# A change to a kernel

A Trainium2 kernel in raw Bass. Each change is traced through the code before it is run; then its result is given, and at the end why.

## The inputs

The reference program's inputs, by name, type and shape:

~~~text
dense_ctx: float32 [2048, 16]
ids: int32 [2048, 39]
tbl_0: float32 [1250, 16]
tbl_1: float32 [1250, 16]
tbl_2: float32 [125000, 16]
tbl_3: float32 [125000, 16]
tbl_4: float32 [12500, 16]
tbl_5: float32 [125000, 16]
tbl_6: float32 [125000, 16]
tbl_7: float32 [125000, 16]
tbl_8: float32 [1250, 16]
tbl_9: float32 [12500, 16]
tbl_10: float32 [12500, 16]
tbl_11: float32 [12500, 16]
tbl_12: float32 [12500, 16]
tbl_13: float32 [12500, 16]
tbl_14: float32 [1000, 16]
tbl_15: float32 [1000, 16]
tbl_16: float32 [125000, 16]
tbl_17: float32 [12500, 16]
tbl_18: float32 [1000, 16]
tbl_19: float32 [1000, 16]
tbl_20: float32 [1250, 16]
tbl_21: float32 [12500, 16]
tbl_22: float32 [1250, 16]
tbl_23: float32 [12500, 16]
tbl_24: float32 [12500, 16]
tbl_25: float32 [1250, 16]
tbl_26: float32 [125000, 16]
tbl_27: float32 [125000, 16]
tbl_28: float32 [1250, 16]
tbl_29: float32 [1250, 16]
tbl_30: float32 [12500, 16]
tbl_31: float32 [12500, 16]
tbl_32: float32 [12500, 16]
tbl_33: float32 [125000, 16]
tbl_34: float32 [125000, 16]
tbl_35: float32 [1250, 16]
tbl_36: float32 [125000, 16]
tbl_37: float32 [1250, 16]
tbl_38: float32 [1250, 16]
W_top1: float32 [272, 512]
b_top1: float32 [512]
W_top2: float32 [512, 256]
b_top2: float32 [256]
W_top3: float32 [256, 1]
L0_rec_w0: float32 [39, 39, 128]
L0_rec_w1: float32 [39, 64, 128]
L0_rec_w2: float32 [39, 64, 128]
L0_rec_b0: float32 [128]
L0_rec_b1: float32 [128]
L0_rec_b2: float32 [128]
~~~

## The kernel

This version passes the check below. Lines that stand in the diff are not repeated here, as marked.

~~~python
import concourse.bass as bass
from concourse import mybir
from contextlib import ExitStack
F32 = mybir.dt.float32
F32R = mybir.dt.float32r
I32 = mybir.dt.int32
ALU = mybir.AluOpType
ACT = mybir.ActivationFunctionType
BATCH, NF, D, S, K1 = 2048, 39, 16, 128, 64
DENSE, H1, H2 = 16, 512, 256
TB = 128
TILES = BATCH // TB
DC = 4
CPT = D // DC
N = DC * TB
R2 = 2 * NF
NO = 3
R0 = NO * NF
# ... lines 19 to 49 stand in the diff
            return ctx.enter_context(nc.sbuf_tensor(name, shape, dt))
        def pb(name, shape):
            return ctx.enter_context(nc.psum_tensor(name, shape, F32))
        def sem(name):
            return ctx.enter_context(nc.semaphore(name))
        ids_sb = sb("ids_sb", [TB, TILES, NF], I32)
        idx = sb("idx", [TB, NF], I32)
# ... lines 57 to 119 stand in the diff
        m2_read = sem("m2_read")
# ... lines 121 to 154 stand in the diff
            for layer in range(3):
                pool.memset(direct[:, layer], 0.0).then_inc(folds, 3)
            pool.memset(ident[:, :], 0.0).then_inc(idx_ready, 1)
            pool.wait_ge(idx_ready, 1)
            pool.affine_select(out=ident[:, :], in_=ident[:, :], compare_op=ALU.not_equal, fill=1.0, base=0,
                               pattern=[[-1, 128]], channel_multiplier=1).then_inc(idx_ready, 1)
            pool.wait_ge(ids_in, 16)
            def settle():
                pool.sem_inc(settled, 1)
            def pick_ids(T):
                settle()
                pool.tensor_copy(idx[:, :], ids_sb[:, bass.ds(T, 1), :].rearrange("p a f -> p (a f)"))\
                    .then_inc(idx_ready, 1)
                pool.wait_ge(idx_ready, T + 3)
                settle()
            def gather(f):
                pool.indirect_dma_start(emb[:, f, :], None, tables[f],
                                        bass.IndirectOffsetOnAxis(ap=idx[:, f:f + 1], axis=0)).then_inc(gathered, 16)
            def split_emb(T):
                pool.wait_ge(gathered, (T + 1) * (16 * NF))
                settle()
                src = emb[:, :, :].rearrange("p f d -> p d f")
                pool.tensor_copy(emb2[:, :, 0, :].bitcast(F32R), src).then_inc(high_done, 1)
                pool.wait_ge(high_done, T + 1)
                pool.tensor_tensor(emb2[:, :, 1, :].bitcast(F32R), src, emb2[:, :, 0, :], ALU.subtract)\
                    .then_inc(emb2_ready, 1)
            def fold(n, layer, T, q):
                rows, col = {0: (slice(0, K1), 0), 1: (slice(K1, S), 0), 2: (slice(0, S), 1)}[layer]
                pool.wait_ge(z_read, Z_CREDIT + n + 1)
                r = direct[rows, layer]
                h = half[rows]
                f = feat[rows, col, bass.ds(T * TB, TB)]
                pool.tensor_tensor(h, r[:, 0:2], r[:, 2:4], ALU.add).then_inc(folds, 1)
                pool.wait_ge(folds, FOLD_CREDIT + 3 * n + 1)
                settle()
                if q == 0:
                    pool.tensor_tensor(f, h[:, 0], h[:, 1], ALU.add).then_inc(folds, 2)
                else:
                    pool.tensor_tensor(f, f, h[:, 0], ALU.add).then_inc(folds, 1)
                    pool.wait_ge(folds, FOLD_CREDIT + 3 * n + 2)
                    settle()
                    pool.tensor_tensor(f, f, h[:, 1], ALU.add).then_inc(folds, 1)
                pool.wait_ge(folds, FOLD_CREDIT + 3 * n + 3)
                settle()
            pick_ids(0)
# ... lines 200 to 298 stand in the diff
                        act.wait_ge(m1_ready, 4 * s + m + 1)
                        if s >= 2:
                            act.wait_ge(m2_ready, 2 * (s - 1))
                        act.activation(h1[:, s % 2, m, :], xb_ps[:, m // 2, m % 2, :], ACT.Relu,
                                       bias=bt1[:, m:m + 1]).then_inc(m1_read, 1)
                if 1 <= s <= BATCH // N:
                    for m in range(H2 // 128):
                        act.wait_ge(m2_ready, 2 * (s - 1) + m + 1)
                        if s >= 3:
                            act.wait_ge(m3_ready, s - 2)
                        act.activation(h2[:, (s - 1) % 2, m, :], z_ps[:, m, :], ACT.Relu,
                                       bias=bt2[:, m:m + 1]).then_inc(m2_read, 1)
                if s >= 2:
                    act.wait_ge(m3_ready, s - 1)
# ... lines 313 to 479 stand in the diff
                    for m in range(H1 // 128):
                        if s:
                            pe.wait_ge(m1_read, 4 * (s - 1) + m + 1)
                        o_ = xb_ps[:, m // 2, m % 2, :]
                        for t in range(2):
                            pe.matmul(o_, wt1[:, t, m * 128:(m + 1) * 128], feat[:, t, cols], start=t == 0, stop=False)
                        if s == 0 and m == 0:
                            pe.wait_ge(dense_in, 16)
                        pe.matmul(o_, wt1d[:, m * 128:(m + 1) * 128], dense[:, cols], start=False, stop=True)\
                            .then_inc(m1_ready, 1)
                if 1 <= s <= BATCH // N:
                    pe.wait_ge(m1_read, 4 * s)
                    for m in range(H2 // 128):
                        if s >= 2:
                            pe.wait_ge(m2_read, 2 * (s - 2) + m + 1)
                        for t in range(H1 // 128):
                            i = pe.matmul(z_ps[:, m, :], wt2[:, t, m * 128:(m + 1) * 128], h1[:, (s - 1) % 2, t, :],
                                          start=t == 0, stop=t == H1 // 128 - 1)
                        i.then_inc(m2_ready, 1)
                if s >= 2:
                    pe.wait_ge(m2_read, 2 * (s - 1))
                    if s >= 3:
                        pe.wait_ge(m3_read, s - 2)
                    for t in range(H2 // 128):
                        i = pe.matmul(aux_ps[0:1, :], wt3[:, t:t + 1], h2[:, (s - 2) % 2, t, :],
                                      start=t == 0, stop=t == H2 // 128 - 1)
                    i.then_inc(m3_ready, 1)
def kernel(**inputs):
    import numpy as np
# ... lines 509 to 541 stand in the diff
        "dense": np.ascontiguousarray(a["dense_ctx"].T),
        "wt1": a["W_top1"], "bt1": np.ascontiguousarray(a["b_top1"].reshape(H1 // 128, 128).T),
# ... lines 544 to 555 stand in the diff
~~~

## The check

Each version is built for the chip and then run in the instruction-level simulator with its race detector on. The run must end, and the outputs must be finite and agree with the reference within bounds. A version can fail by a data race, a semaphore race, a deadlock, NaN or inf, wrong values, a read of memory that it has not written, or a refusal by the build. The simulator fills memory that was never written with NaN and refuses most reads of bytes that still belong to an earlier tile. The race detector takes semaphore waits and drains, with what follows from them, as order. Queue order serves between TensorE's matmuls and transposes, except in the row-tile case below; on another engine it does not order a compute instruction's write after an earlier compute instruction's read, whatever the distance. It also counts as data races, when nothing orders them, two engines on one PSUM bank and 32-partition quadrant, reads included; two matmuls from different row tiles of one tiling mode into one bank and quadrant; and two Pool instructions in which different Q7 cores both read or both write the same 16 partitions, the cores being counted from each operand's start partition. A wait on an engine's compute instruction covers its earlier compute instructions. Most reads of SBUF or PSUM bytes last written under another tensor's name are refused, padding included.

## Change 1, to the kernel above

~~~diff
--- before.py
+++ after.py
@@ -19,31 +19,36 @@
 T0 = 7
 LAST0 = 2 * NF
 T1 = 20
-P1, P0, P2 = 10, 4, 10
-STEPS = P1 + P0 + P2
-L1, L0, L2 = 0, P1, P1 + P0
-SPLIT = set()
+PAIRS = T1 // 2
+PRE = 4
+L1B, L2, STEPS = PAIRS - PRE, PAIRS, 2 * PAIRS
+SPLIT = {0, 1, 2, 4, 5, 6, 7, 8, 10, 11, 12, 13, 15, 16, 17, 18}
 SEL_AHEAD, COPY_AHEAD = 6, 4
-SEL_AHEAD0 = 2
+assert SEL_AHEAD - 2 == PRE == COPY_AHEAD
 RING = 4
-AUX_T, AUX_B = 2, 6
-COPY_T, COPY_B = 6, 9
-RELU0_AT = 17
+XSLOTS = PAIRS + PRE
+TRANSPOSE_AT, X2_AT = 0, 2
+SUM_AT = [3, 5, 7, 9, 11, 12, 14]
+SQUARE_LAG, CONTRACT_LAG = 2, 3
+RELU2_AT, RELU1_AT, RELU0_AT = 3, 9, 19
 SPL = sorted(SPLIT)
-NS = len(SPL)
-PLAIN = [k for k in range(STEPS) if k not in SPLIT and not L0 <= k < L2]
-SELS = P1 + P0
+PLAIN = [k for k in range(STEPS) if k not in SPLIT]
+NS, NS_PRE = len(SPL), sum(L1B <= k < L2 for k in SPL)
 CREDIT = 2
+FOLD_CREDIT = 9
 Z_CREDIT = 1
-FOLD_CREDIT = 9
-def step_no(c, k, last=False):
-    return P0 + STEPS * c + k - (P0 if last and k >= L2 else 0)
-def splits_to(c, k):
-    return NS * c + sum(1 for s in SPL if s <= k)
-def group_no(c, layer, last=False):
-    return 3 * c + {1: 1, 0: 2, 2: 2 if last else 3}[layer]
-PT = dict(step=STEPS * CPT, split=NS * CPT, group=3 * CPT, sel=SELS * CPT, copy=P1 * CPT, aux=2 * CPT)
-def build(nc, ids, tables, sel_d, w0a_d, w0b_d, w1_d, w2_d, b_d, dense_d, wt1_d, bt1_d, wt2_d, bt2_d, wt3_d, out):
+AUX = 1 + T0
+PER = dict(step=STEPS * CPT, split=NS * CPT, group=3 * CPT, sel=PAIRS * CPT, aux=AUX * CPT)
+def step_no(c, k, end=False):
+    return PRE + STEPS * c + k - (PRE if end and k >= L2 else 0)
+def splits_to(c, k, end=False):
+    return NS_PRE + NS * c + sum(s <= k for s in SPL) - (NS_PRE if end and k >= L2 else 0)
+def group_no(c, layer, skipped=0):
+    return 3 * c + {2: 0, 1: 1, 0: 2}[layer] - skipped
+def x_slot(chunk, p):
+    return PRE * (chunk % 2) + p if p < PRE else PRE + p
+def build(nc, ids, tables, sel0_d, sel1_d, inc_d, w0a_d, w0b_d, w1_d, w2_d, b_d, dense_d, wt1_d, bt1_d, wt2_d, bt2_d,
+          wt3_d, out):
     ctx = ExitStack()
     with ctx:
         def sb(name, shape, dt=F32):
@@ -57,63 +62,72 @@
         emb = sb("emb", [TB, NF, D])
         emb2 = sb("emb2", [TB, D, 2, NF])
         x2 = sb("x2", [R2, 2, N], F32R)
-        sel = sb("sel", [R2, T0 + 1 + T1, 128], F32R)
-        base = sb("base", [R0, N])
-        xb = sb("xb", [128, T1, N])
-        xk1 = sb("xk1", [128, N])
+        sel0 = sb("sel0", [R2, T0, R0], F32R)
+        sel1 = sb("sel1", [R2, T1, 128], F32R)
+        sq = sb("sq", [R0, 2, N])
+        xb = sb("xb", [128, XSLOTS, 2, N])
+        xk1 = sb("xk1", [128, 2, N])
         xk2 = sb("xk2", [128, N])
         P = sb("P", [128, RING, 2, N])
-        Ph = sb("Ph", [128, RING if NS else 1, 2, N if NS else 2], F32R)
-        Pl = sb("Pl", [128, RING if NS else 1, 2, N if NS else 2], F32R)
+        Ph = sb("Ph", [128, RING, 2, N], F32R)
+        Pl = sb("Pl", [128, RING, 2, N], F32R)
         w0 = sb("w0", [R0, T0, S])
         wp = sb("wp", [128, len(PLAIN), 2, S])
-        wh = sb("wh", [128, max(NS, 1), 2, S], F32R)
-        wl = sb("wl", [128, max(NS, 1), 2, S], F32R)
+        wh = sb("wh", [128, NS, 2, S], F32R)
+        wl = sb("wl", [128, NS, 2, S], F32R)
         bias = sb("bias", [S, 3])
         direct = sb("direct", [128, 3, DC, TB])
         half = sb("half", [128, 2, TB])
         feat = sb("feat", [128, 2, BATCH])
         ident = sb("ident", [128, 128])
-        wt1 = sb("wt1", [128, 2, H1])
-        wt1d = sb("wt1d", [DENSE, H1])
-        wt2 = sb("wt2", [128, H1 // 128, H2])
         wt3 = sb("wt3", [128, H2 // 128])
         bt1 = sb("bt1", [128, H1 // 128])
         bt2 = sb("bt2", [128, H2 // 128])
-        y_sb = sb("y_sb", [1, BATCH])
-        xflat = xb[:, :, :].rearrange("p t n -> p (t n)")
-        n_sel = (T0 + 1 + T1) * 128
-        sel_st = xflat[0:R2, 0:n_sel].rearrange("p (t m) -> p t m", m=128)
-        w0b_st = xflat[0:R0, n_sel:n_sel + T0 * S].rearrange("p (t m) -> p t m", m=S)
-        o = n_sel + T0 * S
-        w_st = xflat[:, o:o + max(NS, 1) * 2 * S].rearrange("p (q j m) -> p q j m", j=2, m=S)
-        h1 = xb[:, 0:8, :].rearrange("p (u m) n -> p u m n", u=2)
-        h2 = xb[:, 8:12, :].rearrange("p (u m) n -> p u m n", u=2)
-        dense = xb[0:DENSE, 12:16, :].rearrange("p t n -> p (t n)")
+        xflat = xb[:, :, :, :].rearrange("p q j n -> p (q j n)")
+        at = [0]
+        def stage(rows, a, b):
+            at[0] += a * b
+            return xflat[0:rows, at[0] - a * b:at[0]].rearrange("p (a b) -> p a b", b=b)
+        sel0_st, sel1_st, inc = stage(R2, T0, R0), stage(R2, T1, 128), stage(R0, T0, NF)
+        w0a_st, w0b_st = stage(R0, T0, S), stage(R0, T0, S)
+        w_st = stage(128, NS, 2 * S).rearrange("p q (j m) -> p q j m", j=2)
+        xt = xb[:, :, :, :].rearrange("p q j n -> p (q j) n")
+        wt1 = xt[:, 0:2, :]
+        wt1d = xt[0:DENSE, 2, :]
+        wt2 = xt[:, 3:5, :].rearrange("p a (b n) -> p (a b) n", n=H2)
+        h1 = xt[:, 8:16, :].rearrange("p (u m) n -> p u m n", u=2)
+        dense = xt[0:DENSE, 16:20, :].rearrange("p t n -> p (t n)")
+        h2 = xt[:, 20:24, :].rearrange("p (u m) n -> p u m n", u=2)
+        y_sb = xt[0:1, 24:28, :].rearrange("p t n -> p (t n)")
         xb_ps = pb("xb_ps", [128, 2, 2, N])
         z_ps = pb("z_ps", [128, 2, N])
+        z0_ps = pb("z0_ps", [128, N])
         aux_ps = pb("aux_ps", [128, N])
         ids_in = sem("ids_in")
         weights_in = sem("weights_in")
-        weights_act = sem("weights_act")
-        weights_ready = sem("weights_ready")
+        parts_made = sem("parts_made")
+        weights_made = sem("weights_made")
+        incident = sem("incident")
         idx_ready = sem("idx_ready")
         gathered = sem("gathered")
         high_done = sem("high_done")
         emb2_ready = sem("emb2_ready")
+        settled = sem("settled")
         aux_ready = sem("aux_ready")
-        aux_copied = sem("aux_copied")
+        aux_read = sem("aux_read")
         sel_ready = sem("sel_ready")
         xb_copied = sem("xb_copied")
         products = sem("products")
         rounded = sem("rounded")
         low_ready = sem("low_ready")
         steps_done = sem("steps_done")
+        squares_done = sem("squares_done")
         xk1_ready = sem("xk1_ready")
         xk2_ready = sem("xk2_ready")
         z_read = sem("z_read")
         folds = sem("folds")
         dense_in = sem("dense_in")
+        mlp_in = sem("mlp_in")
         m1_ready = sem("m1_ready")
         m1_read = sem("m1_read")
         m2_ready = sem("m2_ready")
@@ -121,34 +135,32 @@
         m3_ready = sem("m3_ready")
         m3_read = sem("m3_read")
         out_done = sem("out_done")
-        settled = sem("settled")
         block = ctx.enter_context(nc.Block())
-        w12 = {1: w1_d, 2: w2_d}
         def dram_pair(k):
-            layer, p = (1, k) if k < L0 else (2, k - L2)
-            return w12[layer][:, 2 * p:2 * p + 2, :]
-        n_loads = 4 + len(PLAIN) + NS + 6
+            if k >= L2:
+                return w2_d[:, 2 * (k - L2):2 * (k - L2) + 2, :]
+            p = (k + PRE) % PAIRS
+            return w1_d[:, 2 * p:2 * p + 2, :]
+        n_loads = 9 + STEPS
+        all_steps = TILES * PER["step"]
         @block.sync
         def _(sp):
             sp.dma_start(ids_sb[:, :, :], ids.rearrange("(t p) f -> p t f", p=TB)).then_inc(ids_in, 16)
-            sp.dma_start(sel_st, sel_d).then_inc(weights_in, 16)
-            sp.dma_start(w0[:, :, :], w0a_d).then_inc(weights_in, 16)
-            sp.dma_start(w0b_st, w0b_d).then_inc(weights_in, 16)
-            sp.dma_start(bias[:, :], b_d).then_inc(weights_in, 16)
+            for dst, src in ((w0a_st, w0a_d), (w0b_st, w0b_d), (inc, inc_d), (sel0_st, sel0_d), (sel1_st, sel1_d),
+                             (bias[:, :], b_d), (wt3[:, :], wt3_d), (bt1[:, :], bt1_d), (bt2[:, :], bt2_d)):
+                sp.dma_start(dst, src).then_inc(weights_in, 16)
             for q, k in enumerate(SPL):
                 sp.dma_start(w_st[:, q], dram_pair(k)).then_inc(weights_in, 16)
             for q, k in enumerate(PLAIN):
                 sp.dma_start(wp[:, q], dram_pair(k)).then_inc(weights_in, 16)
-            sp.dma_start(wt1[:, :, :], wt1_d[0:256, :].rearrange("(t p) n -> p t n", p=128)).then_inc(weights_in, 16)
-            sp.dma_start(wt1d[:, :], wt1_d[256:272, :]).then_inc(weights_in, 16)
-            sp.dma_start(wt2[:, :, :], wt2_d.rearrange("(t p) n -> p t n", p=128)).then_inc(weights_in, 16)
-            sp.dma_start(wt3[:, :], wt3_d).then_inc(weights_in, 16)
-            sp.dma_start(bt1[:, :], bt1_d).then_inc(weights_in, 16)
-            sp.dma_start(bt2[:, :], bt2_d).then_inc(weights_in, 16)
-            sp.wait_ge(products, CREDIT + TILES * PT["step"])
+            sp.wait_ge(products, CREDIT + PRE + all_steps - STEPS)
+            sp.dma_start(wt1, wt1_d[0:256, :].rearrange("(t p) n -> p t n", p=128)).then_inc(mlp_in, 16)
+            sp.dma_start(wt1d, wt1_d[256:272, :]).then_inc(mlp_in, 16)
+            sp.dma_start(wt2, wt2_d.rearrange("(t p) n -> p t n", p=128)).then_inc(mlp_in, 16)
+            sp.wait_ge(products, CREDIT + all_steps - (PAIRS - PRE - 2))
             sp.dma_start(dense, dense_d).then_inc(dense_in, 16)
             sp.wait_ge(m3_read, BATCH // N)
-            sp.dma_start(out.rearrange("(a n) o -> a (n o)", a=1), y_sb[:, :]).then_inc(out_done, 16)
+            sp.dma_start(out.rearrange("(a n) o -> a (n o)", a=1), y_sb).then_inc(out_done, 16)
             sp.wait_ge(out_done, 16)
         @block.gpsimd
         def _(pool):
@@ -200,99 +212,123 @@
             for f in range(NF):
                 gather(f)
             split_emb(0)
-            fold(0, 0, 0, 0)
-            def tile(T, last):
+            for g in range(2):
+                fold(g, 0, 0, g)
+            def tile(T, first=False, last=False):
                 if not last:
                     pool.wait_ge(emb2_ready, T + 1)
                     pick_ids(T + 1)
+                G = T * PER["group"] + 1
                 for c in range(CPT):
-                    end = last and c == CPT - 1
-                    G = T * PT["group"]
-                    fold(G + group_no(c, 1), 1, T, c)
-                    if not end:
-                        fold(G + group_no(c, 0), 0, T + (c + 1) // CPT, (c + 1) % CPT)
-                    if not last and c < 3:
-                        for f in range(13 * c, 13 * c + 13):
+                    skipped = int(last and c == CPT - 1)
+                    if not (first and c == 0):
+                        fold(G + group_no(c, 2, skipped), 2, T - (c == 0), (c - 1) % CPT)
+                    if not last and c < 2:
+                        for f in range(20 * c, min(20 * c + 20, NF)):
                             gather(f)
-                        pool.wait_ge(gathered, 16 * (NF * (T + 1) + 13 * (c + 1)))
-                    if not last and c == 2:
-                        pool.wait_ge(aux_ready, T * PT["aux"] + 2 * c + 3)
+                        pool.wait_ge(gathered, 16 * (NF * (T + 1) + min(20 * c + 20, NF)))
+                    fold(G + group_no(c, 1, skipped), 1, T, c)
+                    if not last and c == 1:
+                        pool.wait_ge(aux_ready, T * PER["aux"] + AUX * (c + 2) + 1)
                         split_emb(T + 1)
-                    fold(G + group_no(c, 2, end), 2, T, c)
-            with pool.Fori(0, TILES - 1) as T:
-                tile(T, False)
-            tile(TILES - 1, True)
+                    if not (last and c >= 2):
+                        fold(G + group_no(c, 0), 0, T + (c + 2) // CPT, (c + 2) % CPT)
+            tile(0, first=True)
+            with pool.Fori(1, TILES - 1) as T:
+                tile(T)
+            tile(TILES - 1, last=True)
+            fold(TILES * PER["group"] - 1, 2, TILES - 1, CPT - 1)
         @block.scalar
         def _(act):
             act.wait_ge(weights_in, 16 * n_loads)
-            act.activation(sel[:, :, :], sel_st, ACT.Copy).then_inc(weights_act, 1)
-            act.activation(y_sb[0:1, 0:1], bias[0:1, 0:1], ACT.Copy).then_inc(z_read, Z_CREDIT)
-            if NS:
-                act.activation(wh[:, :, :, :], w_st, ACT.Copy).then_inc(weights_act, 1)
-            def copy_aux(number, dst, rows):
+            act.activation(sel0[:, :, :], sel0_st, ACT.Copy).then_inc(parts_made, 1)
+            act.activation(sel1[:, :, :], sel1_st, ACT.Copy).then_inc(parts_made, 1)
+            act.activation(wh[:, :, :, :], w_st, ACT.Copy).then_inc(parts_made, 1)
+            act.activation(half[0:1, 0, 0:1], bias[0:1, 0:1], ACT.Copy).then_inc(z_read, Z_CREDIT)
+            def copy_x2(number, slot):
                 act.wait_ge(aux_ready, number + 1)
-                act.activation(dst, aux_ps[0:rows, :], ACT.Copy).then_inc(aux_copied, 1)
-            def copy_xb(T, c, p):
-                act.wait_ge(sel_ready, T * PT["sel"] + P0 + SELS * c + p + 1)
-                act.activation(xb[:, 2 * p:2 * p + 2, :], xb_ps[:, (P0 + SELS * c + p) % 2], ACT.Copy)\
-                    .then_inc(xb_copied, 1)
-            def relu(T, c, layer, last=False):
-                n = group_no(c, layer, last) if c >= 0 else 0
-                end = {1: L0, 0: L2, 2: STEPS}[layer] - 1
-                z = z_ps[:, n % 2]
-                act.wait_ge(steps_done, T * PT["step"] + step_no(c, end, last) + 1 if c >= 0 else P0)
+                act.activation(x2[:, slot, :], aux_ps[0:R2, :], ACT.Copy).then_inc(aux_read, 1)
+            def square(number, t):
+                rows = LAST0 if t == T0 - 1 else R0
+                act.wait_ge(aux_ready, number + 1)
+                act.activation(sq[0:rows, t % 2, :], aux_ps[0:rows, :], ACT.Square).then_inc(aux_read, 1)
+            def copy_xb(T, v, slot):
+                act.wait_ge(sel_ready, T * PER["sel"] + v + 1)
+                act.activation(xb[:, slot], xb_ps[:, v % 2], ACT.Copy).then_inc(xb_copied, 1)
+            def round_(T, s):
+                act.wait_ge(products, T * PER["step"] + s + 1 + CREDIT)
+                act.activation(Ph[:, s % RING], P[:, s % RING], ACT.Copy).then_inc(rounded, 1)
+            def relu(layer, chunk, n, before, z):
                 lo, hi = slice(0, K1), slice(K1, S)
                 b = bias[:, layer:layer + 1]
                 if layer < 2:
-                    xk, ready = ((xk1, xk1_ready), (xk2, xk2_ready))[layer]
+                    xk, ready = ((xk1[:, chunk % 2], xk1_ready), (xk2, xk2_ready))[layer]
                     act.activation(xk[lo, :], z[lo], ACT.Relu, bias=b[lo])
                     act.activation(xk[hi, :], z[lo], ACT.Relu, bias=b[lo]).then_inc(ready, 1)
                 rows_in = slice(0, S) if layer == 2 else hi
                 rows_out = (lo, hi, slice(0, S))[layer]
-                n = T * PT["group"] + n
-                if c >= 0:
-                    act.wait_ge(folds, FOLD_CREDIT + 3 * (n - (2 if layer == 0 or (last and layer == 2) else 3)) + 1)
-                else:
-                    act.wait_ge(folds, FOLD_CREDIT)
+                act.wait_ge(folds, FOLD_CREDIT + (3 * before + 1 if before is not None else 0))
                 act.activation(direct[rows_out, layer].rearrange("p d b -> p (d b)"), z[rows_in], ACT.Relu,
                                bias=b[rows_in]).then_inc(z_read, 1)
-            copy_aux(0, x2[:, 0, :], R2)
-            copy_aux(1, base[:, :], R0)
-            act.wait_ge(weights_ready, 1 + bool(NS))
-            for p in range(COPY_AHEAD):
-                copy_xb(0, 0, p)
-            relu(0, -1, 0)
-            def tile(T, last):
+            act.wait_ge(weights_made, 4)
+            for g in range(2):
+                copy_x2(AUX * g, g)
+                for t in range(T0):
+                    square(AUX * g + 1 + t, t)
+                for v in (0, 1) if g == 0 else range(2, PRE):
+                    copy_xb(0, v, v)
+                act.wait_ge(squares_done, g + 1)
+                relu(0, g, g, g - 1 if g else None, z0_ps)
+            for s in range(PRE):
+                if s < COPY_AHEAD:
+                    copy_xb(0, PRE + s, x_slot(0, PRE + s))
+                if L1B + s in SPLIT:
+                    round_(0, s)
+            def tile(T, first=False, last=False):
+                G = T * PER["group"] + 1
                 for c in range(CPT):
                     end = last and c == CPT - 1
+                    no0 = last and c >= 2
+                    skipped = int(end)
                     for k in range(STEPS):
-                        if end and L0 <= k < L2:
-                            continue
-                        if k + COPY_AHEAD < P1:
-                            p = k + COPY_AHEAD
-                            act.wait_ge(products, T * PT["step"] + step_no(c - 1, L2 + p) + 1 + CREDIT)
-                            copy_xb(T, c, p)
-                        if k + COPY_AHEAD >= STEPS and not end:
-                            p = k + COPY_AHEAD - STEPS
-                            act.wait_ge(products, T * PT["step"] + step_no(c, L2 + p) + 1 + CREDIT)
-                            copy_xb(T, c + 1, p)
-                        if k == COPY_T and not end:
-                            copy_aux(T * PT["aux"] + 2 * c + 2, x2[:, (c + 1) % 2, :], R2)
-                        if k == COPY_B and not end:
-                            copy_aux(T * PT["aux"] + 2 * c + 3, base[:, :], R0)
-                        if k in SPLIT:
-                            s = step_no(c, k, end)
-                            act.wait_ge(products, T * PT["step"] + s + 1 + CREDIT)
-                            act.activation(Ph[:, s % RING], P[:, s % RING], ACT.Copy).then_inc(rounded, 1)
-                        if k == L0 - 1:
-                            relu(T, c, 1, end)
-                        if k == RELU0_AT and not end:
-                            relu(T, c, 0)
-                        if k == STEPS - 1:
-                            relu(T, c, 2, end)
-            with act.Fori(0, TILES - 1) as T:
-                tile(T, False)
-            tile(TILES - 1, True)
+                        v = k + COPY_AHEAD
+                        if v < PAIRS and not (end and v >= L1B):
+                            if v < L1B:
+                                act.wait_ge(products, T * PER["step"] + step_no(c - 1, L2 + PRE + v) + 1 + CREDIT)
+                                copy_xb(T, PRE + PAIRS * c + v, x_slot(c, PRE + v))
+                            else:
+                                copy_xb(T, PRE + PAIRS * c + v, x_slot(c + 1, v - L1B))
+                        if v >= STEPS and not end:
+                            v -= STEPS
+                            act.wait_ge(products, T * PER["step"] + step_no(c, L2 + PRE + v) + 1 + CREDIT)
+                            copy_xb(T, PRE + PAIRS * (c + 1) + v, x_slot(c + 1, PRE + v))
+                        aux = T * PER["aux"] + AUX * (c + 2)
+                        if k == X2_AT and not no0:
+                            copy_x2(aux, c % 2)
+                        if k - SQUARE_LAG in SUM_AT and not no0:
+                            t = SUM_AT.index(k - SQUARE_LAG)
+                            square(aux + 1 + t, t)
+                        if k == RELU2_AT and not (first and c == 0):
+                            act.wait_ge(steps_done, T * PER["step"] + step_no(c - 1, STEPS - 1) + 1)
+                            n = G + group_no(c, 2, skipped)
+                            relu(2, c - 1, n, None if first and c == 1 else n - 3 + skipped, z_ps[:, (c - 1) % 2])
+                        if k == RELU1_AT:
+                            act.wait_ge(steps_done, T * PER["step"] + step_no(c, L1B - 1) + 1)
+                            n = G + group_no(c, 1, skipped)
+                            relu(1, c, n, None if first and c == 0 else n - 3 + skipped, z_ps[:, c % 2])
+                        if k in SPLIT and not (end and L1B <= k < L2):
+                            round_(T, step_no(c, k, end))
+                        if k == RELU0_AT and not no0:
+                            act.wait_ge(squares_done, T * CPT + c + 3)
+                            n = G + group_no(c, 0)
+                            relu(0, c + 2, n, n - (2 if first and c == 0 else 3), z0_ps)
+            tile(0, first=True)
+            with act.Fori(1, TILES - 1) as T:
+                tile(T)
+            tile(TILES - 1, last=True)
+            act.wait_ge(steps_done, all_steps)
+            n = TILES * PER["group"] - 1
+            relu(2, CPT - 1, n, n - 2, z_ps[:, (CPT - 1) % 2])
             for s in range(BATCH // N + 2):
                 if s < BATCH // N:
                     for m in range(H1 // 128):
@@ -313,167 +349,183 @@
                     act.activation(y_sb[0:1, (s - 2) * N:(s - 1) * N], aux_ps[0:1, :], ACT.Copy).then_inc(m3_read, 1)
         @block.vector
         def _(dve):
-            dve.memset(half[:, 0, 0:1], 0.0).then_inc(products, CREDIT)
+            dve.memset(half[:, 1, 0:1], 0.0).then_inc(products, CREDIT)
             dve.wait_ge(weights_in, 16 * n_loads)
-            dve.tensor_tensor(w0[:, :, :], w0[:, :, :], w0b_st, ALU.add).then_inc(weights_ready, 1)
-            if NS:
-                dve.wait_ge(weights_act, 2)
-                dve.tensor_tensor(wl[:, :, :, :], w_st, wh[:, :, :, :], ALU.subtract).then_inc(weights_ready, 1)
-            def product(s, T, k, c):
-                out_ = P[:, s % RING]
-                if k < L0:
-                    dve.wait_ge(xb_copied, T * PT["copy"] + P1 * c + k + 1)
-                    a, b, rows = xb[:, 2 * k:2 * k + 2, :], xk1, 128
-                elif k < L2:
-                    j = k - L0
-                    if c < 0:
-                        dve.wait_ge(sel_ready, j + 1)
-                        a = xb_ps[:, j % 2]
-                    else:
-                        dve.wait_ge(sel_ready, T * PT["sel"] + P0 + SELS * c + P1 + j + 1)
-                        a = xb_ps[:, (P0 + SELS * c + P1 + j) % 2]
-                    b, rows = base, R0
-                else:
-                    a, b, rows = xb[:, 2 * (k - L2):2 * (k - L2) + 2, :], xk2, 128
-                n = 2
-                if k == L2 - 1:
-                    rows, n = LAST0, 1
-                dve.tensor_tensor(out_[0:rows, 0:n], a[0:rows, 0:n],
-                                  b[0:rows, :].unsqueeze(1).broadcast_to([rows, n, N]), ALU.mult)\
+            dve.tensor_tensor(w0a_st, w0a_st, w0b_st, ALU.add).then_inc(weights_made, 1)
+            dve.wait_ge(weights_made, 1)
+            dve.tensor_scalar(w0[:, :, :], w0a_st, 0.5, None, ALU.mult).then_inc(weights_made, 1)
+            dve.wait_ge(parts_made, 3)
+            dve.tensor_tensor(wl[:, :, :, :], w_st, wh[:, :, :, :], ALU.subtract).then_inc(weights_made, 1)
+            dve.wait_ge(incident, 1)
+            dve.wait_ge(weights_made, 2)
+            dve.scalar_tensor_tensor(out=w0[0:NF, 0, :], in0=aux_ps[0:NF, 0:S], scalar=-0.5, in1=w0a_st[0:NF, 0, :],
+                                     op0=ALU.mult, op1=ALU.add).then_inc(weights_made, 1)
+            def product(T, s, slot, xk):
+                dve.tensor_tensor(P[:, s % RING], xb[:, slot], xk.unsqueeze(1).broadcast_to([128, 2, N]), ALU.mult)\
                     .then_inc(products, 1)
-            dve.wait_ge(aux_copied, 2)
-            for j in range(P0):
-                product(j, 0, L0 + j, -1)
-            def tile(T, last):
+            def low(T, s, count):
+                dve.wait_ge(rounded, T * PER["split"] + count)
+                dve.tensor_tensor(Pl[:, s % RING], P[:, s % RING], Ph[:, s % RING], ALU.subtract)\
+                    .then_inc(low_ready, 1)
+            dve.wait_ge(xk1_ready, 1)
+            for s in range(PRE):
+                dve.wait_ge(xb_copied, s + 1)
+                product(0, s, s, xk1[:, 0])
+                if s and L1B + s - 1 in SPLIT:
+                    low(0, s - 1, sum(L1B <= q < L1B + s for q in SPL))
+            if L2 - 1 in SPLIT:
+                low(0, PRE - 1, NS_PRE)
+            def tile(T, last=False):
                 for c in range(CPT):
                     end = last and c == CPT - 1
+                    waiting = None
                     for k in range(STEPS):
-                        if end and L0 <= k < L2:
+                        if end and L1B <= k < L2:
+                            if waiting:
+                                low(T, *waiting)
+                                waiting = None
                             continue
                         s = step_no(c, k, end)
-                        if k == L1:
-                            dve.wait_ge(xk1_ready, T * CPT + c + 1)
-                        if k == L0:
-                            dve.wait_ge(aux_copied, T * PT["aux"] + 2 * c + 4)
+                        if k == L1B:
+                            dve.wait_ge(xk1_ready, T * CPT + c + 2)
                         if k == L2:
                             dve.wait_ge(xk2_ready, T * CPT + c + 1)
-                        dve.wait_ge(steps_done, T * PT["step"] + s - RING + 1)
-                        product(s, T, k, c)
-                        if k - 1 in SPLIT:
-                            r = s - 1
-                            dve.wait_ge(rounded, T * PT["split"] + splits_to(c, k - 1))
-                            dve.tensor_tensor(Pl[:, r % RING], P[:, r % RING], Ph[:, r % RING], ALU.subtract)\
-                                .then_inc(low_ready, 1)
+                        if k < L2:
+                            dve.wait_ge(xb_copied, T * PER["sel"] + PRE + PAIRS * c + k + 1)
+                        dve.wait_ge(steps_done, T * PER["step"] + s - RING + 1)
+                        if k < L1B:
+                            product(T, s, x_slot(c, PRE + k), xk1[:, c % 2])
+                        elif k < L2:
+                            product(T, s, x_slot(c + 1, k - L1B), xk1[:, (c + 1) % 2])
+                        else:
+                            product(T, s, x_slot(c, k - L2), xk2[:, :])
+                        if waiting:
+                            low(T, *waiting)
+                        waiting = (s, splits_to(c, k, end)) if k in SPLIT else None
+                    if waiting:
+                        low(T, *waiting)
             with dve.Fori(0, TILES - 1) as T:
-                tile(T, False)
-            tile(TILES - 1, True)
+                tile(T)
+            tile(TILES - 1, last=True)
         @block.tensor
         def _(pe):
-            def select(number, which, tiles, rows, wait):
-                if wait:
-                    pe.wait_ge(*wait)
-                for j, t in enumerate(tiles):
-                    m = pe.matmul(xb_ps[0:rows, number % 2, j, :], sel[:, t, 0:rows], which, start=True, stop=True)
-                m.then_inc(sel_ready, 1)
-            def tiles0(j):
-                return [2 * j, 2 * j + 1] if j < P0 - 1 else [2 * j]
-            def transposes(c, quarter):
+            def transposes(quarter):
                 for d in range(DC):
                     m = pe.transpose(aux_ps[0:R2, d * TB:(d + 1) * TB],
                                      emb2[:, quarter * DC + d, :, :].rearrange("p a f -> p (a f)"), ident[:, :])
                 m.then_inc(aux_ready, 1)
-            def base_rows(slot):
-                pe.matmul(aux_ps[0:R0, :], sel[:, T0, 0:R0], x2[:, slot, :], start=True, stop=True)\
+            def sums(t, slot):
+                rows = LAST0 if t == T0 - 1 else R0
+                pe.matmul(aux_ps[0:rows, :], sel0[:, t, 0:rows], x2[:, slot, :], start=True, stop=True)\
                     .then_inc(aux_ready, 1)
-            def contract0(s, j, z):
-                for i, t in enumerate(tiles0(j)):
-                    rows = LAST0 if t == T0 - 1 else R0
-                    m = pe.matmul(z, w0[0:rows, t, :], P[0:rows, s % RING, i, :], start=t == 0, stop=t == T0 - 1)
+            def contract0(t):
+                rows = LAST0 if t == T0 - 1 else R0
+                m = pe.matmul(z0_ps[:, :], w0[0:rows, t, :], sq[0:rows, t % 2, :], start=t == 0, stop=t == T0 - 1)
+                if t == T0 - 1:
+                    m.then_inc(squares_done, 1)
+            def select(v, p, slot):
+                for j in range(2):
+                    m = pe.matmul(xb_ps[:, v % 2, j, :], sel1[:, 2 * p + j, :], x2[:, slot, :], start=True, stop=True)
+                m.then_inc(sel_ready, 1)
+            def contract(T, s, k, count, z, start, stop):
+                if k not in SPLIT:
+                    pe.wait_ge(products, T * PER["step"] + s + 1 + CREDIT)
+                    for j in range(2):
+                        m = pe.matmul(z, wp[:, PLAIN.index(k), j, :], P[:, s % RING, j, :], start=start and j == 0,
+                                      stop=stop and j == 1)
+                else:
+                    q = SPL.index(k)
+                    pe.wait_ge(rounded, T * PER["split"] + count)
+                    for j in range(2):
+                        for i, w in enumerate((wh, wl)):
+                            pe.matmul(z, w[:, q, j, :], Ph[:, s % RING, j, :], start=start and i + j == 0, stop=False)
+                    pe.wait_ge(low_ready, T * PER["split"] + count)
+                    for j in range(2):
+                        m = pe.matmul(z, wh[:, q, j, :], Pl[:, s % RING, j, :], start=False, stop=stop and j == 1)
                 m.then_inc(steps_done, 1)
+            pe.wait_ge(weights_in, 16 * n_loads)
+            pe.wait_ge(weights_made, 1)
+            for t in range(T0):
+                m = pe.matmul(aux_ps[0:NF, 0:S], inc[:, t, :], w0a_st[:, t, :], start=t == 0, stop=t == T0 - 1)
+            m.then_inc(incident, 1)
+            pe.wait_ge(weights_made, 4)
+            pe.wait_ge(parts_made, 2)
             pe.wait_ge(idx_ready, 2)
             pe.wait_ge(emb2_ready, 1)
-            transposes(-1, 0)
-            pe.wait_ge(weights_act, 1 + bool(NS))
-            pe.wait_ge(weights_ready, 1 + bool(NS))
-            pe.wait_ge(weights_in, 16 * n_loads)
-            pe.wait_ge(aux_copied, 1)
-            base_rows(0)
-            for j in range(P0):
-                if j < 2:
-                    select(j, x2[:, 0, :], tiles0(j), R0, None)
-            for j in range(P0):
-                pe.wait_ge(products, CREDIT + j + 1)
-                contract0(j, j, z_ps[:, 0, :])
-                if j + 2 < P0:
-                    select(j + 2, x2[:, 0, :], tiles0(j + 2), R0, None)
-            for p in range(SEL_AHEAD):
-                wait = (products, CREDIT + p + 3) if p < 2 else (xb_copied, p - 1)
-                select(P0 + p, x2[:, 0, :], [T0 + 1 + 2 * p, T0 + 2 + 2 * p], 128, wait)
-            def tile(T, last):
+            for g in range(2):
+                if g:
+                    pe.wait_ge(aux_read, AUX * g)
+                transposes(g)
+                for t in range(T0):
+                    pe.wait_ge(aux_read, AUX * g + 1 + t)
+                    sums(t, g)
+                    if t:
+                        if t == 1:
+                            pe.wait_ge(z_read, Z_CREDIT + g)
+                        contract0(t - 1)
+                pe.wait_ge(aux_read, AUX * (g + 1))
+                contract0(T0 - 1)
+                for v in (0, 1) if g == 0 else range(2, PRE):
+                    if v >= 2:
+                        pe.wait_ge(xb_copied, v - 1)
+                    select(v, v, 0)
+            for s in range(-2, PRE):
+                v = s + SEL_AHEAD
+                pe.wait_ge(xb_copied, v - 1)
+                select(v, v, 0)
+                if s >= 0:
+                    contract(0, s, L1B + s, sum(L1B <= q <= L1B + s for q in SPL), z_ps[:, 0, :], s == 0, False)
+            def tile(T, first=False, last=False):
+                G = T * PER["group"] + 1
                 for c in range(CPT):
                     end = last and c == CPT - 1
-                    def select1(cc, p):
-                        if p < 2:
-                            wait = (products, T * PT["step"] + step_no(cc - 1, L0 + P0 - 2 + p) + 1 + CREDIT)
-                        else:
-                            wait = (xb_copied, T * PT["copy"] + P1 * cc + p - 1)
-                        select(P0 + SELS * cc + p, x2[:, cc % 2, :], [T0 + 1 + 2 * p, T0 + 2 + 2 * p], 128, wait)
+                    no0 = last and c >= 2
+                    skipped = int(end)
+                    z = z_ps[:, c % 2, :]
                     for k in range(STEPS):
-                        if end and L0 <= k < L2:
+                        v = k + SEL_AHEAD
+                        cv = c
+                        if v >= STEPS:
+                            v, cv = v - STEPS, c + 1
+                        if v < PAIRS and not (end and (cv > c or v >= L1B)):
+                            n = PRE + PAIRS * cv + v
+                            pe.wait_ge(xb_copied, T * PER["sel"] + n - 1)
+                            if v < L1B:
+                                select(n, PRE + v, cv % 2)
+                            else:
+                                select(n, v - L1B, (cv + 1) % 2)
+                        aux = T * PER["aux"] + AUX * (c + 2)
+                        if k == TRANSPOSE_AT and not no0:
+                            pe.wait_ge(emb2_ready, T + 1 + (c + 2) // CPT)
+                            pe.wait_ge(aux_read, aux)
+                            transposes((c + 2) % CPT)
+                        if k - CONTRACT_LAG in SUM_AT and not no0:
+                            t = SUM_AT.index(k - CONTRACT_LAG)
+                            if t == 0:
+                                n = G + group_no(c - 1, 0) if not (first and c == 0) else 1
+                                pe.wait_ge(z_read, Z_CREDIT + n + 1)
+                            pe.wait_ge(aux_read, aux + 2 + t)
+                            contract0(t)
+                        if k in SUM_AT and not no0:
+                            t = SUM_AT.index(k)
+                            pe.wait_ge(aux_read, aux + 1 + t)
+                            sums(t, c % 2)
+                        if end and L1B <= k < L2:
                             continue
-                        if k + SEL_AHEAD < P1:
-                            select1(c, k + SEL_AHEAD)
-                        if k + SEL_AHEAD >= STEPS and not end:
-                            select1(c + 1, k + SEL_AHEAD - STEPS)
-                        if L0 <= k + SEL_AHEAD0 < L2 and not end:
-                            j = k + SEL_AHEAD0 - L0
-                            if j < 2:
-                                wait = (xb_copied, T * PT["copy"] + P1 * c + P1 - 1 + j)
-                            else:
-                                wait = (products, T * PT["step"] + step_no(c, L0 + j - 2) + 1 + CREDIT)
-                            select(P0 + SELS * c + P1 + j, x2[:, (c + 1) % 2, :], tiles0(j), R0, wait)
-                        if k == AUX_T and not end:
-                            pe.wait_ge(emb2_ready, T + 1 + (c + 1) // CPT)
-                            pe.wait_ge(aux_copied, T * PT["aux"] + 2 * c + 2)
-                            transposes(c, (c + 1) % CPT)
-                        if k == AUX_B and not end:
-                            pe.wait_ge(aux_copied, T * PT["aux"] + 2 * c + 3)
-                            base_rows((c + 1) % 2)
-                        layer = 1 if k < L0 else 0 if k < L2 else 2
-                        n = group_no(c, layer, end)
-                        z = z_ps[:, n % 2, :]
-                        s = step_no(c, k, end)
-                        first = k in (L1, L0, L2)
-                        if first:
-                            pe.wait_ge(z_read, Z_CREDIT + T * PT["group"] + n - 1)
-                        if layer == 0:
-                            pe.wait_ge(products, T * PT["step"] + s + 1 + CREDIT)
-                            contract0(s, k - L0, z)
-                            continue
-                        final = k in (L0 - 1, STEPS - 1)
-                        if k not in SPLIT:
-                            pe.wait_ge(products, T * PT["step"] + s + 1 + CREDIT)
-                            for j in range(2):
-                                m = pe.matmul(z, wp[:, PLAIN.index(k), j, :], P[:, s % RING, j, :],
-                                              start=first and j == 0, stop=final and j == 1)
-                        else:
-                            q = SPL.index(k)
-                            pe.wait_ge(rounded, T * PT["split"] + splits_to(c, k))
-                            for j in range(2):
-                                for i, w in enumerate((wh, wl)):
-                                    pe.matmul(z, w[:, q, j, :], Ph[:, s % RING, j, :],
-                                              start=first and i + j == 0, stop=False)
-                            pe.wait_ge(low_ready, T * PT["split"] + splits_to(c, k))
-                            for j in range(2):
-                                m = pe.matmul(z, wh[:, q, j, :], Pl[:, s % RING, j, :], start=False,
-                                              stop=final and j == 1)
-                        m.then_inc(steps_done, 1)
-            with pe.Fori(0, TILES - 1) as T:
-                tile(T, False)
-            tile(TILES - 1, True)
-            groups = TILES * PT["group"]
+                        if k == L1B and not (first and c == 0):
+                            pe.wait_ge(z_read, Z_CREDIT + G + group_no(c, 2) + 1)
+                        if k == L2:
+                            pe.wait_ge(z_read, Z_CREDIT + G + group_no(c, 1, skipped) + 1)
+                        contract(T, step_no(c, k, end), k, splits_to(c, k, end),
+                                 z_ps[:, (c + 1) % 2, :] if L1B <= k < L2 else z, k in (L1B, L2), k in (L1B - 1, STEPS - 1))
+            tile(0, first=True)
+            with pe.Fori(1, TILES - 1) as T:
+                tile(T)
+            tile(TILES - 1, last=True)
+            groups = TILES * PER["group"]
             pe.wait_ge(z_read, Z_CREDIT + groups)
             pe.wait_ge(folds, FOLD_CREDIT + 3 * groups)
+            pe.wait_ge(mlp_in, 3 * 16)
             for s in range(BATCH // N + 2):
                 if s < BATCH // N:
                     cols = slice(s * N, (s + 1) * N)
@@ -509,33 +561,36 @@
     import concourse.bacc as bacc
     from concourse.bass_utils import run_bass_kernel_spmd
     a = {k: np.ascontiguousarray(v) for k, v in inputs.items()}
-    sel = np.zeros((2, NF, T0 + 1 + T1, 128), np.float32)
-    for t in range(T0 + 1):
-        for r in range(NO):
-            offset = NO * t + r if t < T0 else 0
-            for i in range(NF):
-                sel[:, (i + offset) % NF, t, r * NF + i] = 1
-    for t in range(T1):
-        for j in range(2):
-            sel[:, min(2 * t + j, NF - 1), T0 + 1 + t, j * K1:(j + 1) * K1] = 1
+    i = np.arange(NF)
+    sel0 = np.zeros((2, NF, T0, NO, NF), np.float32)
+    inc = np.zeros((NO, NF, T0, NF), np.float32)
+    sel1 = np.zeros((2, NF, T1, 2, K1), np.float32)
     w = a["L0_rec_w0"]
     w0a = np.zeros((NO, NF, T0, S), w.dtype)
     w0b = np.zeros((NO, NF, T0, S), w.dtype)
-    i = np.arange(NF)
     for t in range(T0):
         for r in range(NO):
             offset = NO * t + r
-            if offset <= NF // 2:
-                w0a[r, :, t] = w[i, (i + offset) % NF]
-                if offset:
-                    w0b[r, :, t] = w[(i + offset) % NF, i]
+            if offset > NF // 2:
+                continue
+            j = (i + offset) % NF
+            sel0[:, i, t, r, i] = 1
+            sel0[:, j, t, r, i] = 1
+            w0a[r, :, t] = w[i, j]
+            if offset:
+                w0b[r, :, t] = w[j, i]
+                inc[r, i, t, i] = 1
+                inc[r, i, t, j] = 1
+    for t in range(T1):
+        for j in range(2):
+            sel1[:, min(2 * t + j, NF - 1), t, j] = 1
     def tiled(w):
         p = np.zeros((2 * T1, K1, S), w.dtype)
         p[:NF] = w
         return np.ascontiguousarray(p.reshape(T1, 2 * K1, S).transpose(1, 0, 2))
     arrays = {
         "ids": a["ids"],
-        "sel": sel.reshape(R2, T0 + 1 + T1, 128),
+        "sel0": sel0.reshape(R2, T0, R0), "sel1": sel1.reshape(R2, T1, 128), "inc": inc.reshape(R0, T0, NF),
         "w0a": w0a.reshape(R0, T0, S), "w0b": w0b.reshape(R0, T0, S),
         "w1": tiled(a["L0_rec_w1"]), "w2": tiled(a["L0_rec_w2"]),
         "b": np.ascontiguousarray(np.stack([a["L0_rec_b0"], a["L0_rec_b1"], a["L0_rec_b2"]], axis=1)),
@@ -544,12 +599,12 @@
         "wt2": a["W_top2"], "bt2": np.ascontiguousarray(a["b_top2"].reshape(H2 // 128, 128).T),
         "wt3": np.ascontiguousarray(a["W_top3"].reshape(H2 // 128, 128).T),
     }
+    names = list(arrays)
     for f in range(NF):
         arrays[f"tbl_{f}"] = a[f"tbl_{f}"]
     nc = bacc.Bacc("TRN2", target_bir_lowering=False, num_devices=1)
     ap = {k: nc.dram_tensor(f"{k}_in", v.shape, mybir.dt.from_np(v.dtype), kind="ExternalInput").ap()
           for k, v in arrays.items()}
     out = nc.dram_tensor("y_out", (BATCH, 1), F32, kind="ExternalOutput").ap()
-    build(nc, ap["ids"], [ap[f"tbl_{f}"] for f in range(NF)], ap["sel"], ap["w0a"], ap["w0b"], ap["w1"], ap["w2"],
-          ap["b"], ap["dense"], ap["wt1"], ap["bt1"], ap["wt2"], ap["bt2"], ap["wt3"], out)
+    build(nc, ap["ids"], [ap[f"tbl_{f}"] for f in range(NF)], *[ap[k] for k in names[1:]], out)
     return run_bass_kernel_spmd(nc, [{f"{k}_in": v for k, v in arrays.items()}], core_ids=[0]).results[0]["y_out"]
~~~

### Trace

1. Hunks in order:
 - Constants: STEPS=20, L1B=6, L2=10, PRE=4, SPLIT has 16 steps, AUX=8, and new numbering helpers.
 - Buffers: `sel0`, `sel1`, `sq`, two-slot `xk1`, 14-slot `xb`, full `Ph/Pl/wh/wl`. The MLP weights, h1, h2, dense and y become views of `xb`. `z0_ps` and new semaphores are added.
 - Sync: new load list, and late MLP loads.
 - Pool: fold order, and gathers in batches of 20 and 19.
 - Scalar: squares, slots, relu numbering.
 - Vector: weight correction; all products now come from `xb`.
 - Tensor: sums, squares contraction, selects.
 - Host: `sel0`, `inc`, `sel1`.

2. Space, bytes per partition: ids 2496, idx 156, emb 2496, emb2 4992, x2 4096, sel0 3276, sel1 10240, sq 4096, xb 57344, xk1 4096, xk2 2048, P+Ph+Pl 49152, w0 3584, wp 4096, wh+wl 32768, direct 6144, half 1024, feat 16384, ident 512, small 44. The sum is 209044. The Trainium skill's SBUF page gives about 208 KiB usable, so about 3,800 remain and modest padding fits. PSUM: 4+2+1+1 = 8 banks.

3. Does staging fit in `xflat`? 819+2560+273+896+896+4096 = 9540 of 14336 elements. Is it read before `copy_xb` overwrites it? Scalar waits `weights_made` 4. The fourth increment follows `parts_made` 3 (Scalar's reads) and `incident` 1 (PE's reads), both waited by Vector. Loads: 9 in the tuple + 16 + 4 = 29 = `9 + STEPS`.

4. Is the square identity right? For a pair, x_i x_j = ½(x_i+x_j)² − ½x_i² − ½x_j². `w0` is 0.5·W everywhere, then rows 0..38 of t=0 become `-0.5*aux_ps + w0a_st`. At offset 0, `sel0` is 1 once, so sq is x_i² with weight w_ii minus half the incident sum, which `inc` collects. Offset 20 stays zero, and t=6 has 78 rows. The `scalar_tensor_tensor` has only one PSUM input. Its overwrite of `w0` follows `wait_ge(weights_made, 2)`. The values are correct.

5. `aux_ps` and `sq`. Chunk c+2 numbers from aux = 32T+8(c+2). Sum t waits `aux + 1 + t`, the previous read; contraction t waits `aux + 2 + t`. Sums run at k=3,5,7,9,11,12,14 and contractions at 6,8,10,12,14,15,17. Can square t overwrite `sq[t%2]` before contraction t−2? At k=12 contraction 3 is issued ahead of sum 5, and at k=14 contraction 4 ahead of sum 6. Square t waits on sum t, which covers the contraction. The incidence result in `aux_ps` is protected by PE's `weights_made` 4.

6. Does the compressed spacing deadlock? PE at k=12, sum 5, waits for square 4, which Scalar issues at k=13. Scalar must first round step 12; its product needs `steps_done` only through k=8. Square 4 needs sum 4 from PE k=11. This resolves. Sum 6 at k=14 needs square 5 at Scalar k=14, which needs product 13 and PE through k=9. Contraction 6 at k=17 needs Scalar k=16, hence product 15 and PE through k=11.

7. Selects and copies. The prologue selects 0..9 and copies 0..7. Tile c=0, k=0 selects n=10 into `xb_ps[0]`, waiting `xb_copied` 9, the copy n=8 done at Scalar k=0. At k=16, select v=2 waits for the copy Scalar makes at k=16; that copy needs product 14 and the select from k=14. At k=19 the copy needs product 17. No cycle appears. In the prologue PE's select 9 waits 8 copies, and the eighth needs only select 7 and round 2.

8. `xb` slots. Chunk c+1 pairs 0..3 go to slots 4((c+1)%2)+p at Scalar k=2..5. Their last readers were chunk c−1's layer 2 products. No wait on `products` stands on that copy, but `round_` at k=0 and k=1 has already waited for a chunk c product, which covers the earlier Vector reads. Pairs 4..9 use explicit waits: k=16 waits product L2+4, k=1 waits chunk c−1's L2+9.

9. `xk1` and `x2`. Relu 0 for chunk c+2 writes `xk1[c%2]` at k=19; its last reader is chunk c step 5, covered by Scalar's round 18. Vector at k=6 waits `xk1_ready` 4T+c+2, exactly chunk c+1. `copy_x2` writes slot c%2 after transposes that PE queues behind chunk c's last select, at k=19 of c−1. `xk2` is rewritten at k=9, after rounds in chunk c.

10. Group numbers. Prologue 0,1; tile 0 starts relu 1 n=2, relu 0 n=3, then relu 2 n=4. Pool folds follow the same order. T=1, c=0: relu 2 n=13, predecessor 10 = n−3. Last tile G=181: c=3 gives 189 and 190, the final relu 2 is 191 with `before` 189. PE awaits 193 = 1+192. Layer 1 at c=3 has `n-3+skipped` = 188 = G+7, correct.

11. `z_ps`: layer 1 of c+1 opens bank (c+1)%2 at k=6, after `z_read` for relu 2 of c−1; Scalar's relu 1 at k=9 reads the other bank. At k=10 PE waits relu 1 before restarting bank c%2. `z0_ps` waits n = G+3c−1, the previous relu 0; for T=1, c=0 that is 12, tile 0's last.

12. Rings and counts. Product s waits `steps_done` s−3, and PE step s−4, where it is split, has awaited rounded and low, so P, Ph and Pl are free. `splits_to`: 3 + 16c + count, less 3 in the final layer 2, matching the skipped 6, 7, 8. At the final k=6 Vector flushes the pending low of step 5.

13. Pool. `split_emb(T+1)` at c=1 waits 32T+25, the quarter 3 transposes. PE at c=2 waits `emb2_ready` T+2. Could folds block it? Pool reaches the split after relu 1 of c=1, and that relu needs nothing from tile T+1. Gathers of 20 and 19 follow `emb2_ready` T+1, so `emb` is free.

14. MLP views. The wt loads fill slots 0..2 after products through chunk 62; the last chunk uses 4..13, and no chunk 64 copy occurs. Dense, slots 8 and 9, waits for all but four products, so pairs 4 and 5 are finished. h1 (4..7), h2 (10,11) and y (12,13) are written after `steps_done` all. All views carry the name `xb`, and `mlp_in` 48 matches three loads.

15. Setup writes: Scalar's `half` scrap and Vector's memset precede fold 0 through `z_read` 2, since relu 0 followed `weights_made` 4. Semaphores such as `products` and `z_read` each have one incrementing engine.

16. No fault was found. The riskiest access is the reuse of the alternating `xb` slots without a direct wait on `products`, closed by `round_` at k=0 with its `act.wait_ge(products, ...)`. The remaining doubt is the narrow SBUF margin. The forecast is a pass.

Verdict before the run: it passes the check (chance of passing: 83 in 100).

### Result

The version passed the check.

## Why change 1 passed

A near version deadlocked:

~~~text
DeadlockException: Deadlock detected!
simulate(): machine quiescent with 11 timeline(s) still parked — deadlock:
  Core 0: PE waits for ACT, ACT waits for PE.
  The program has branches, so an instruction said to be still to come may never run.
  Core 0: PE is stuck at I-3821 (EventSemaphore, just before kernel.py:438): z_read (Sem121) is 4 and must be >= 5. ACT I-1163 (Activation, kernel.py:271) would add 1, but comes 18 instructions after I-1132, where ACT is stuck; 32 more instructions would add to it.
[cut]
~~~

From that version to this one:

~~~diff
--- before.py
+++ after.py
@@ -45,5 +45,5 @@
     return NS_PRE + NS * c + sum(s <= k for s in SPL) - (NS_PRE if end and k >= L2 else 0)
 def group_no(c, layer, skipped=0):
-    return 3 * c + {2: 1, 1: 2, 0: 3}[layer] - skipped
+    return 3 * c + {2: 0, 1: 1, 0: 2}[layer] - skipped
 def x_slot(chunk, p):
     return PRE * (chunk % 2) + p if p < PRE else PRE + p
@@ -382,4 +382,7 @@
                     for k in range(STEPS):
                         if end and L1B <= k < L2:
+                            if waiting:
+                                low(T, *waiting)
+                                waiting = None
                             continue
                         s = step_no(c, k, end)
~~~

It holds because every wait on `z_read` asks for the count that Scalar's relu order really produces. In tile 0, G = 1. The credit and prologue relus 0 and 1 bring `z_read` to 3, and relu 1 of chunk 0 brings it to 4. At `k == L2` PE waits for `Z_CREDIT + G + group_no(c, 1, skipped) + 1`. With `{2: 0, 1: 1, 0: 2}` that is 1+1+1+1 = 4, which is met.

The near version's `{2: 1, 1: 2, 0: 3}` made it 5. Its message says `z_read` "is 4 and must be >= 5". The message prints no value of `k`; among PE's printed waits only this one gives 5 there. The next increment, likely relu 0 at k=19, stands 18 instructions after Scalar's stop, so each engine waits for the other.

The second hunk guards another cycle, which that run never reached (not run). In the last chunk, steps 6 to 9 are skipped. Without the flush, `low` for step 5 would follow the product at k=10. That product waits for `xk2_ready`, hence for relu 1, hence for PE's step 5, hence for that `low`.

The rule comes from the code and the message: a wait is met only if the increments it counts can come before it.

On a chip. No chip run of this version is shown, and a pass in the simulator leaves that open.

The trace in hindsight. The forecast was right. Step 10 decided it: it numbered the groups from the prologue, relu 1 n=2, relu 0 n=3, relu 2 n=4, and checked the last tile up to 191, which is what the near version got wrong. Step 12 named the flush, "At the final k=6 Vector flushes the pending low of step 5", without spelling out the cycle it prevents. One summary line is loose: step 1 says the MLP weights, h1, h2 and dense "become" views of `xb`, but `h1`, `h2` and `dense` were views of it already, and `wt3` keeps its own buffer. The recount agrees with 209044 bytes, 9540 staged elements, 29 loads and the wait for 193. The result settles the doubt that step 16 raised over step 2's margin: the SBUF space sufficed for the build. No verdict rested on left-out lines.

To carry over. When a change reorders or renumbers groups behind a counting semaphore, count the real increments from the prologue through the first and last trips against each wait. When a last trip skips steps, check that work deferred from the step before is issued ahead of any wait that depends on it.
